# Conditional MoE layer with token scatter to per-expert DRAM regions, dynamic expert tiles and split float32r products, on hand-placed semaphores

A Trainium2 kernel in raw Bass, reviewed for correctness before it was run.

## The reference

~~~python
import numpy as np
import jax
import jax.numpy as jnp
def _softmax(x, axis=-1):
    return jax.nn.softmax(x, axis=axis)
def _gelu(x):
    return jax.nn.gelu(x, approximate=True)
def _silu(x):
    return jax.nn.silu(x)
def _sigmoid(x):
    return jax.nn.sigmoid(x)
def _layernorm(x, axis=-1, eps=1e-05):
    m = jnp.mean(x, axis=axis, keepdims=True)
    v = jnp.var(x, axis=axis, keepdims=True)
    return (x - m) / jnp.sqrt(v + eps)
def _scatter_add(tgt, idx, src, axis=0):
    return tgt.at[idx].add(src)
def _segment_sum(src, seg, n):
    return jax.ops.segment_sum(src, seg, n)
kernel_name = 'mk_cond_seq_d1_seqx_r8_09b598'
def setup_inputs(seed: int=0):
    np.random.seed(seed)
    _w = jnp.asarray
    def _rec_inputs():
        import jax
        import jax.numpy as jnp
        _rk = jax.random.key(seed)
        x = -0.0002928 + 1 * jax.random.normal(jax.random.fold_in(_rk, 1), (128, 32, 128), jnp.float32)
        _lenS = 32 - jax.random.randint(jax.random.fold_in(_rk, 7), (128,), 0, max(1, 32 // 4) + 1, jnp.int32)
        _lenS2 = 32 - jax.random.randint(jax.random.fold_in(_rk, 8), (128,), 0, max(1, 32 // 4) + 1, jnp.int32)
        itok_B_6_14 = jax.random.randint(jax.random.fold_in(_rk, 11), (128,), 6, 15, jnp.int32)
        return (x, itok_B_6_14)
    x, itok_B_6_14 = _rec_inputs()
    def _L0_cond_setup():
        import jax, jax.numpy as jnp
        import numpy as np
        D = 128
        E = 8
        FF = 512
        TOPK = 2
        S = 32
        SE = 64
        SH = 128
        B, T = (2, 256)
        def _forward(x, subject_ids, ln_g, ln_b, subj_emb, hyp_w1, hyp_b1, hyp_w2, hyp_b2, sty_w1, sty_b1, sty_w2, sty_b2, router_w, exp_w1, exp_b1, exp_w2, exp_b2):
            mu = x.mean(-1, keepdims=True)
            var = x.var(-1, keepdims=True)
            h = (x - mu) * jax.lax.rsqrt(var + 1e-05) * ln_g + ln_b
            m_t = h.mean(1, keepdims=True)
            v_t = h.var(1, keepdims=True)
            h_norm = (h - m_t) * jax.lax.rsqrt(v_t + 1e-08)
            se = subj_emb[subject_ids]
            hyp = jax.nn.relu(se @ hyp_w1 + hyp_b1) @ hyp_w2 + hyp_b2
            sty = jax.nn.relu(hyp @ sty_w1 + sty_b1) @ sty_w2 + sty_b2
            gamma, beta = jnp.split(sty, 2, axis=-1)
            gamma = jax.nn.softplus(gamma) + 1e-08
            h = h_norm * gamma[:, None, :] + beta[:, None, :]
            h_flat = h.reshape(-1, D)
            probs = jax.nn.softmax(h_flat @ router_w, axis=-1)
            gates, idx = jax.lax.top_k(probs, TOPK)
            gates = gates / gates.sum(-1, keepdims=True)
            N = h_flat.shape[0]
            combine = jnp.zeros((N, E), h_flat.dtype).at[jnp.arange(N)[:, None], idx].add(gates)
            hid = jax.nn.relu(jnp.einsum('nd,edf->nef', h_flat, exp_w1) + exp_b1)
            eout = jnp.einsum('nef,efd->ned', hid, exp_w2) + exp_b2
            y = jnp.einsum('ned,ne->nd', eout, combine)
            return x + y.reshape(x.shape)
        key = jax.random.key(seed)
        ks = jax.random.split(key, 16)
        n = lambda k, sh, s=0.02: jax.random.normal(k, sh, dtype=jnp.float32) * s
        return {'x': jax.random.normal(ks[0], (B, T, D), dtype=jnp.float32), 'subject_ids': jax.random.randint(ks[1], (B,), 0, S), 'ln_g': jnp.ones((D,), jnp.float32), 'ln_b': jnp.zeros((D,), jnp.float32), 'subj_emb': n(ks[2], (S, SE)), 'hyp_w1': n(ks[3], (SE, SH), 1.0 / np.sqrt(SE)), 'hyp_b1': jnp.zeros((SH,), jnp.float32), 'hyp_w2': n(ks[4], (SH, SH), 1.0 / np.sqrt(SH)), 'hyp_b2': jnp.zeros((SH,), jnp.float32), 'sty_w1': n(ks[5], (SH, SH // 2), 1.0 / np.sqrt(SH)), 'sty_b1': jnp.zeros((SH // 2,), jnp.float32), 'sty_w2': n(ks[6], (SH // 2, 2 * D), 1.0 / np.sqrt(SH // 2)), 'sty_b2': jnp.zeros((2 * D,), jnp.float32), 'router_w': n(ks[7], (D, E), 1.0 / np.sqrt(D)), 'exp_w1': n(ks[8], (E, D, FF), 1.0 / np.sqrt(D)), 'exp_b1': jnp.zeros((E, FF), jnp.float32), 'exp_w2': n(ks[9], (E, FF, D), 1.0 / np.sqrt(FF)), 'exp_b2': jnp.zeros((E, D), jnp.float32)}
    _L0_cond_all = _L0_cond_setup()
    _L0_cond_in = {k: v for k, v in _L0_cond_all.items() if k in ('ln_g', 'ln_b', 'subj_emb', 'hyp_w1', 'hyp_b1', 'hyp_w2', 'hyp_b2', 'sty_w1', 'sty_b1', 'sty_w2', 'sty_b2', 'router_w', 'exp_w1', 'exp_b1', 'exp_w2', 'exp_b2')}
    del _L0_cond_all
    return {'x': x, 'itok_B_6_14': itok_B_6_14, 'L0_cond_ln_g': _L0_cond_in['ln_g'], 'L0_cond_ln_b': _L0_cond_in['ln_b'], 'L0_cond_subj_emb': _L0_cond_in['subj_emb'], 'L0_cond_hyp_w1': _L0_cond_in['hyp_w1'], 'L0_cond_hyp_b1': _L0_cond_in['hyp_b1'], 'L0_cond_hyp_w2': _L0_cond_in['hyp_w2'], 'L0_cond_hyp_b2': _L0_cond_in['hyp_b2'], 'L0_cond_sty_w1': _L0_cond_in['sty_w1'], 'L0_cond_sty_b1': _L0_cond_in['sty_b1'], 'L0_cond_sty_w2': _L0_cond_in['sty_w2'], 'L0_cond_sty_b2': _L0_cond_in['sty_b2'], 'L0_cond_router_w': _L0_cond_in['router_w'], 'L0_cond_exp_w1': _L0_cond_in['exp_w1'], 'L0_cond_exp_b1': _L0_cond_in['exp_b1'], 'L0_cond_exp_w2': _L0_cond_in['exp_w2'], 'L0_cond_exp_b2': _L0_cond_in['exp_b2']}
def reference(x, itok_B_6_14, L0_cond_ln_g, L0_cond_ln_b, L0_cond_subj_emb, L0_cond_hyp_w1, L0_cond_hyp_b1, L0_cond_hyp_w2, L0_cond_hyp_b2, L0_cond_sty_w1, L0_cond_sty_b1, L0_cond_sty_w2, L0_cond_sty_b2, L0_cond_router_w, L0_cond_exp_w1, L0_cond_exp_b1, L0_cond_exp_w2, L0_cond_exp_b2):
    import jax
    import jax.numpy as jnp
    def _L0_cond_ref(x, subject_ids, ln_g, ln_b, subj_emb, hyp_w1, hyp_b1, hyp_w2, hyp_b2, sty_w1, sty_b1, sty_w2, sty_b2, router_w, exp_w1, exp_b1, exp_w2, exp_b2):
        import jax, jax.numpy as jnp
        import numpy as np
        D = 128
        E = 8
        FF = 512
        TOPK = 2
        S = 32
        SE = 64
        SH = 128
        B, T = (2, 256)
        def _forward(x, subject_ids, ln_g, ln_b, subj_emb, hyp_w1, hyp_b1, hyp_w2, hyp_b2, sty_w1, sty_b1, sty_w2, sty_b2, router_w, exp_w1, exp_b1, exp_w2, exp_b2):
            mu = x.mean(-1, keepdims=True)
            var = x.var(-1, keepdims=True)
            h = (x - mu) * jax.lax.rsqrt(var + 1e-05) * ln_g + ln_b
            m_t = h.mean(1, keepdims=True)
            v_t = h.var(1, keepdims=True)
            h_norm = (h - m_t) * jax.lax.rsqrt(v_t + 1e-08)
            se = subj_emb[subject_ids]
            hyp = jax.nn.relu(se @ hyp_w1 + hyp_b1) @ hyp_w2 + hyp_b2
            sty = jax.nn.relu(hyp @ sty_w1 + sty_b1) @ sty_w2 + sty_b2
            gamma, beta = jnp.split(sty, 2, axis=-1)
            gamma = jax.nn.softplus(gamma) + 1e-08
            h = h_norm * gamma[:, None, :] + beta[:, None, :]
            h_flat = h.reshape(-1, D)
            probs = jax.nn.softmax(h_flat @ router_w, axis=-1)
            gates, idx = jax.lax.top_k(probs, TOPK)
            gates = gates / gates.sum(-1, keepdims=True)
            N = h_flat.shape[0]
            combine = jnp.zeros((N, E), h_flat.dtype).at[jnp.arange(N)[:, None], idx].add(gates)
            hid = jax.nn.relu(jnp.einsum('nd,edf->nef', h_flat, exp_w1) + exp_b1)
            eout = jnp.einsum('nef,efd->ned', hid, exp_w2) + exp_b2
            y = jnp.einsum('ned,ne->nd', eout, combine)
            return x + y.reshape(x.shape)
        return _forward(x, subject_ids, ln_g, ln_b, subj_emb, hyp_w1, hyp_b1, hyp_w2, hyp_b2, sty_w1, sty_b1, sty_w2, sty_b2, router_w, exp_w1, exp_b1, exp_w2, exp_b2)
    x = _L0_cond_ref(x, itok_B_6_14, L0_cond_ln_g, L0_cond_ln_b, L0_cond_subj_emb, L0_cond_hyp_w1, L0_cond_hyp_b1, L0_cond_hyp_w2, L0_cond_hyp_b2, L0_cond_sty_w1, L0_cond_sty_b1, L0_cond_sty_w2, L0_cond_sty_b2, L0_cond_router_w, L0_cond_exp_w1, L0_cond_exp_b1, L0_cond_exp_w2, L0_cond_exp_b2)
    return x
_drawn_inputs = setup_inputs
def setup_inputs(seed=0):
    import zlib
    import numpy as np
    out = dict(_drawn_inputs(seed))
    spreads = {'L0_cond_ln_g': (1.0, 0.2),
     'L0_cond_ln_b': (0.0, 0.1),
     'L0_cond_hyp_b1': (0.0, 0.1),
     'L0_cond_hyp_b2': (0.0, 0.1),
     'L0_cond_sty_b1': (0.0, 0.1),
     'L0_cond_sty_b2': (0.0, 0.1),
     'L0_cond_exp_b1': (0.0, 0.1),
     'L0_cond_exp_b2': (0.0, 0.1)}
    factors = {}
    for name, (base, spread) in spreads.items():
        noise = np.random.default_rng([zlib.crc32(name.encode()), seed]).standard_normal(out[name].shape)
        drawn = base * np.exp(spread * noise) if base else spread * noise
        out[name] = jnp.asarray(drawn.astype(out[name].dtype))
    for name, factor in factors.items():
        out[name] = (out[name] * factor).astype(out[name].dtype)
    return out
~~~

## The kernel

A first version; none has passed the check yet.

The kernel normalises each token, modulates it with a subject style, routes it to two of eight experts, and scatters token rows with gate and return index into per-expert regions of a DRAM buffer. It then runs 39 tiles of 128 rows per half of the sequence, picking each tile's expert at run time. The expert products use float32r high and low parts to keep near-fp32 accuracy at the faster rate. Results are scattered back by token index and added to the input, with each engine running its own software-pipelined loop.

~~~python
import concourse.bass as bass
from concourse import mybir
from contextlib import ExitStack
B, T, D = 128, 32, 128
E, FF = 8, 512
SE, SH, S2 = 64, 128, 64
P = 128
FC = FF // P
TOPK = 2
GROUPS = 2
TG = T // GROUPS
CHUNK = 8
NCH = T // CHUNK
ROW = D + 2
MIN_TILES = TOPK * TG * B // P
TILES = MIN_TILES + E - 1
NT = GROUPS * TILES
REGION = TG * B + P
GROUP_ROWS = E * REGION + (E - 1) * P
NOWHERE = 1 << 20
RING = 8
EPS_LN, EPS_IN, EPS_SP = 1e-5, 1e-8, 1e-8
BIG = 1e30
def later(i, n):
    return i >= n if isinstance(i, int) else True
def each_tile(eng, n_tiles, whole, step):
    for k in range(min(RING, n_tiles)):
        step(0, k)
    if whole > 1:
        with eng.Fori(1, whole, 1) as turn:
            for k in range(RING):
                step(turn, k)
    for i in range(max(whole, 1) * RING, n_tiles):
        step(i // RING, i % RING)
def conditional_moe_kernel(nc, x, ids, ln_g, ln_b, subj_emb, hyp_w1, hyp_b1, hyp_w2, hyp_b2,
                           sty_w1, sty_b1, sty_w2, sty_b2, router_w, exp_w1, exp_b1, exp_w2, exp_b2, out):
    fp32, f32r, i32 = mybir.dt.float32, mybir.dt.float32r, mybir.dt.int32
    ALU, ACT, AX = mybir.AluOpType, mybir.ActivationFunctionType, mybir.AxisListType
    ctx = ExitStack()
    with ctx:
        def sb(name, shape, dt=fp32):
            return ctx.enter_context(nc.sbuf_tensor(name, shape, dt))
        def sem(name):
            return ctx.enter_context(nc.semaphore(name))
        rows = nc.dram_tensor("rows", [GROUPS * GROUP_ROWS, ROW], fp32, kind="Internal").ap()
        results = nc.dram_tensor("results", [TOPK * B * T, D], fp32, kind="Internal").ap()
        X = sb("X", [P, T, D])
        Z = sb("Z", [P, T, D])
        Q = sb("Q", [P, T, D])
        H = sb("H", [P, T, ROW])
        raw1 = H[:, :, :].rearrange("p t r -> p (t r)")[:, 0:E * FF]
        raw2 = Z[:, :, :].rearrange("p t d -> p (t d)")
        rawb = Q[:, :, :].rearrange("p t d -> p (t d)")
        W1h, W1l, W2h, W2l = (sb(n, [P, E * FF], f32r) for n in ("W1h", "W1l", "W2h", "W2l"))
        BIAS = sb("BIAS", [P, E * FF], f32r)
        pick1 = sb("pick1", [P, P], f32r)
        pick2 = sb("pick2", [P, P], f32r)
        pickf = sb("pickf", [P, 2, P])
        ident = sb("ident", [P, P])
        lower = sb("lower", [P, P])
        ones = sb("ones", [P, 2 * P])
        filling = sb("filling", [P, ROW])
        idx = sb("idx", [P, 1], i32)
        se = sb("se", [P, SE])
        seT = sb("seT", [SE, P])
        hyp1T = sb("hyp1T", [SH, P])
        hyp2T = sb("hyp2T", [SH, P])
        sty1T = sb("sty1T", [S2, P])
        w_hyp1 = sb("w_hyp1", [SE, SH])
        w_hyp2 = sb("w_hyp2", [SH, SH])
        w_sty1 = sb("w_sty1", [SH, S2])
        w_sty2 = sb("w_sty2", [S2, 2 * D])
        b_hyp1 = sb("b_hyp1", [SH, 1])
        b_hyp2 = sb("b_hyp2", [SH, 1])
        b_sty1 = sb("b_sty1", [S2, 1])
        b_sty2 = sb("b_sty2", [1, 2 * D])
        w_router = sb("w_router", [D, E])
        gB = sb("gB", [P, D])
        bB = sb("bB", [P, D])
        stats = sb("stats", [P, T, 6])
        st = sb("st", [P, 5, T])
        gam = sb("gam", [P, 4, D])
        co = sb("co", [P, 10, D])
        mk = sb("mk", [P, TOPK, T * E])
        rt = sb("rt", [P, 6, T * E])
        rs = sb("rs", [P, 8, T])
        gate = sb("gate", [P, TOPK, T])
        tie = sb("tie", [P, E])
        tie_i = sb("tie_i", [P, E], i32)
        both = sb("both", [P, GROUPS * E * TG])
        scan = sb("scan", [P, 1 + GROUPS * E * TG])
        cnt = sb("cnt", [P, 4, GROUPS * E])
        first = sb("first", [P, GROUPS * E])
        first_i = sb("first_i", [P, GROUPS * E], i32)
        place = sb("place", [P, TOPK, T], i32)
        tt = sb("tt", [1, 6, GROUPS * E])
        tt_i = sb("tt_i", [1, 2, GROUPS * E], i32)
        tw = sb("tw", [1, 3, TILES * E])
        at = sb("at", [1, TILES])
        at_i = sb("at_i", [1, TILES], i32)
        tn = sb("tn", [1, 4, TILES])
        row_of = sb("row_of", [1, NT], i32)
        expert_of = sb("expert_of", [1, NT], i32)
        fill_at = sb("fill_at", [1, GROUPS * E], i32)
        tile_in = sb("tile_in", [P, RING, ROW])
        hTh, hTl = sb("hTh", [P, 2, P], f32r), sb("hTl", [P, 2, P], f32r)
        hid = sb("hid", [P, 2, FF])
        gTh, gTl = sb("gTh", [P, 2, FF], f32r), sb("gTl", [P, 2, FF], f32r)
        y = sb("y", [P, 4, D])
        ps = ctx.enter_context(nc.psum_tensor("ps", [P, 8, 512], fp32))
        pSeT, pHyp1, pHyp2, pSty1 = ps[0:SE, 0, 0:P], ps[0:SH, 0, P:2 * P], ps[0:SH, 0, 2 * P:3 * P], ps[0:S2, 0, 3 * P:4 * P]
        pSty = ps[:, 1, 0:2 * D]
        pMean, pVar = ps[:, 2, :], ps[:, 3, :]
        pLogit = ps[:, 1, 2 * D:2 * D + T * E]
        pCount = ps[:, 0, 0:2 * GROUPS * E]
        pHT = [ps[:, 4 + n, :] for n in range(4)]
        pHid, pGT = [ps[:, n, :] for n in range(2)], [ps[:, 2 + n, :] for n in range(2)]
        pTile, pY = [ps[:, 4 + n, 0:P] for n in range(2)], [ps[:, 6 + n, 0:D] for n in range(2)]
        x_in = [sem(f"x_in{c}") for c in range(NCH)]
        ids_in, se_in, style_in, norm_in = sem("ids_in"), sem("se_in"), sem("style_in"), sem("norm_in")
        stage_in = [sem(f"stage_in{n}") for n in range(3)]
        consts, bias_zero = sem("consts"), sem("bias_zero")
        pool_step, dve_step, act_step = sem("pool_step"), sem("dve_step"), sem("act_step")
        seT_ps, seT_sb, hyp1_ps, hyp1_sb, hyp2_ps, hyp2_sb, sty1_ps, sty1_sb, sty_ps = (
            sem(n) for n in ("seT_ps", "seT_sb", "hyp1_ps", "hyp1_sb", "hyp2_ps", "hyp2_sb", "sty1_ps", "sty1_sb", "sty_ps"))
        gamma_ln = sem("gamma_ln")
        var_ready, sd_ready, z_ready, mean_ps = sem("var_ready"), sem("sd_ready"), sem("z_ready"), sem("mean_ps")
        zc_ready, sq_ready, var_ps, vt_ready, sdt_ready = (
            sem(n) for n in ("zc_ready", "sq_ready", "var_ps", "vt_ready", "sdt_ready"))
        h_ready, hT_ps, hT_sb, logit_ps = sem("h_ready"), sem("hT_ps"), sem("hT_sb"), sem("logit_ps")
        d_ready, exp_ready, runs_ready, count_ps = sem("d_ready"), sem("exp_ready"), sem("runs_ready"), sem("count_ps")
        place_ready, gate_ready, fill_ready, tiles_ready = (
            sem(n) for n in ("place_ready", "gate_ready", "fill_ready", "tiles_ready"))
        w_hi, w_lo = sem("w_hi"), sem("w_lo")
        sent = [[sem(f"sent{c}_{k}") for k in range(TOPK)] for c in range(NCH)]
        filled = [sem(f"filled{g}") for g in range(GROUPS)]
        loaded = [sem(f"loaded{n}") for n in range(RING)]
        returned = [sem(f"returned{n}") for n in range(4)]
        to_return = sem("to_return")
        tile_ps, tile_hi, tile_lo = sem("tile_ps"), sem("tile_hi"), sem("tile_lo")
        hid_ps, hid_sb, g_ps, g_hi, g_lo, y_ps, y_sb = (
            sem(n) for n in ("hid_ps", "hid_sb", "g_ps", "g_hi", "g_lo", "y_ps", "y_sb"))
        back_in = [[sem(f"back{c}_{k}") for k in range(TOPK)] for c in range(NCH)]
        out_ready, out_done = sem("out_ready"), sem("out_done")
        block = ctx.enter_context(nc.Block())
        def times_returned(turn, k):
            return 16 * (2 * turn + k // 4 + 1)
        @block.sync
        def _(sp):
            for c in range(NCH):
                sp.dma_start(X[:, c * CHUNK:(c + 1) * CHUNK, :], x[:, c * CHUNK:(c + 1) * CHUNK, :]).then_inc(x_in[c], 16)
            sp.dma_start(raw1.rearrange("d (e f) -> d e f", e=E), exp_w1.rearrange("e d f -> d e f")).then_inc(stage_in[0], 16)
            sp.wait_ge(h_ready, T // 4)
            sp.dma_start(raw2.rearrange("p (n d) -> p n d", d=D),
                         exp_w2.rearrange("e (c p) d -> p (e c) d", p=P)).then_inc(stage_in[1], 16)
            sp.wait_ge(consts, 1)
            sp.wait_ge(fill_ready, 1)
            for g in range(GROUPS):
                for n in range(E - 1):
                    r = g * GROUP_ROWS + E * REGION + n * P
                    sp.dma_start(rows[r:r + P, :], filling[:, :]).then_inc(filled[g], 16)
                for e in range(E):
                    j = g * E + e
                    r = sp.value_load(fill_at[0:1, j:j + 1], min_val=0, max_val=GROUPS * GROUP_ROWS - P)
                    sp.dma_start(rows[bass.ds(r, P), :], filling[:, :]).then_inc(filled[g], 16)
            sp.wait_ge(bias_zero, 1)
            for r in (0, 32):
                sp.dma_start(rawb[r:r + 1, :], exp_b1.rearrange("(a e) f -> a (e f)", a=1)).then_inc(stage_in[2], 16)
            for r in (64, 96):
                sp.dma_start(rawb[r:r + 1, :].rearrange("a (e f) -> a e f", e=E)[:, :, 0:D],
                             exp_b2.rearrange("(a e) d -> a e d", a=1)).then_inc(stage_in[2], 16)
            sp.wait_ge(tiles_ready, 1)
            def load(turn, k):
                i = turn * RING + k
                r = sp.value_load(row_of[0:1, bass.ds(i, 1)], min_val=0, max_val=GROUPS * GROUP_ROWS - P)
                if later(turn, 1):
                    sp.wait_ge(returned[k % 4], times_returned(turn - 1, k))
                sp.dma_start(tile_in[:, k, :], rows[bass.ds(r, P), :]).then_inc(loaded[k], 16)
            def group_written(g):
                for c in range(g * NCH // GROUPS, (g + 1) * NCH // GROUPS):
                    for k in range(TOPK):
                        sp.wait_ge(sent[c][k], 16 * CHUNK)
                sp.wait_ge(filled[g], 16 * (2 * E - 1))
            group_written(0)
            for k in range(RING):
                load(0, k)
            with sp.Fori(1, TILES // RING, 1) as turn:
                for k in range(RING):
                    load(turn, k)
            for i in range(TILES // RING * RING, TILES):
                load(i // RING, i % RING)
            group_written(1)
            whole = -(-TILES // RING)
            for i in range(TILES, whole * RING):
                load(i // RING, i % RING)
            with sp.Fori(whole, NT // RING, 1) as turn:
                for k in range(RING):
                    load(turn, k)
            for i in range(NT // RING * RING, NT):
                load(i // RING, i % RING)
            for n in range(4):
                sp.wait_ge(returned[n], 16 * len(range(n, NT, 4)))
            res = results.rearrange("(k b t) d -> k b t d", k=TOPK, b=B)
            for c in range(NCH):
                t = slice(c * CHUNK, (c + 1) * CHUNK)
                sp.dma_start(Z[:, t, :], res[0][:, t, :]).then_inc(back_in[c][0], 16)
                sp.dma_start(Q[:, t, :], res[1][:, t, :]).then_inc(back_in[c][1], 16)
            for c in range(NCH):
                t = slice(c * CHUNK, (c + 1) * CHUNK)
                sp.wait_ge(out_ready, c + 1)
                sp.dma_start(out[:, t, :], X[:, t, :]).then_inc(out_done, 16)
            sp.wait_ge(out_done, 16 * NCH)
        @block.gpsimd
        def _(pool):
            steps = [0]
            def settle(ins):
                steps[0] += 1
                ins.then_inc(pool_step, 1)
                pool.wait_ge(pool_step, steps[0])
            pool.wait_ge(ids_in, 16)
            pool.indirect_dma_start(out=se[:, :], out_offset=None, in_=subj_emb[:, :],
                                    in_offset=bass.IndirectOffsetOnAxis(ap=idx[:, 0:1], axis=0)).then_inc(se_in, 16)
            pool.memset(ident[:, :], 0.0)
            pool.memset(lower[:, :], 1.0)
            pool.memset(ones[:, :], 1.0)
            pool.memset(scan[:, 0:1], 0.0)
            pool.memset(pickf[:, :, :], 0.0)
            settle(pool.memset(filling[:, :], 0.0))
            for r in (0, 32):
                settle(pool.memset(pickf[r:r + 1, 0, :], 1.0))
            for r in (64, 96):
                settle(pool.memset(pickf[r:r + 1, 1, :], 1.0))
            pool.iota(filling[:, D + 1:D + 2].bitcast(i32), [[0, 1]], base=NOWHERE, channel_multiplier=0)
            pool.affine_select(out=ident[:, :], in_=ident[:, :], compare_op=ALU.not_equal, fill=1.0,
                               base=0, pattern=[[-1, P]], channel_multiplier=1)
            pool.affine_select(out=lower[:, :], in_=lower[:, :], compare_op=ALU.is_gt, fill=0.0,
                               base=0, pattern=[[1, P]], channel_multiplier=-1)
            pool.iota(at_i[:, :], [[P, TILES]], base=0, channel_multiplier=0)
            pool.iota(first_i[:, :], [[GROUP_ROWS, GROUPS], [REGION, E]], base=-1, channel_multiplier=0)
            settle(pool.iota(tie_i[:, :], [[-1, E]], base=E, channel_multiplier=0))
            pool.tensor_copy(at[:, :], at_i[:, :])
            pool.tensor_copy(first[:, :], first_i[:, :])
            pool.tensor_copy(pick1[:, :], pickf[:, 0, :])
            pool.tensor_copy(pick2[:, :], pickf[:, 1, :])
            pool.tensor_copy(tie[:, :], tie_i[:, :]).then_inc(consts, 1)
            pool.wait_ge(w_hi, 1)
            pool.tensor_tensor(W1l[:, :], raw1, W1h[:, :].bitcast(fp32), ALU.subtract).then_inc(w_lo, 1)
            pool.wait_ge(w_lo, 1)
            settle(pool.iota(H[:, :, D + 1:D + 2].bitcast(i32), [[1, T], [0, 1]], base=0, channel_multiplier=T))
            def send(c, k):
                for t in range(c * CHUNK, (c + 1) * CHUNK):
                    pool.indirect_dma_start(out=rows[:, :], out_offset=bass.IndirectOffsetOnAxis(ap=place[:, k, t:t + 1], axis=0),
                                            in_=H[:, t, :], in_offset=None).then_inc(sent[c][k], 16)
            def turn_over(c):
                pool.wait_ge(sent[c][0], 16 * CHUNK)
                t = slice(c * CHUNK, (c + 1) * CHUNK)
                pool.iota(H[:, t, D + 1:D + 2].bitcast(i32), [[1, CHUNK], [0, 1]], base=B * T + c * CHUNK, channel_multiplier=T)
                settle(pool.tensor_copy(H[:, t, D:D + 1], gate[:, 1, t].rearrange("p (t a) -> p t a", a=1)))
            def give_back(turn, k):
                i = turn * RING + k
                pool.wait_ge(y_sb, i + 1)
                pool.sem_inc(to_return, 1)
                pool.indirect_dma_start(out=results[:, :],
                                        out_offset=bass.IndirectOffsetOnAxis(ap=tile_in[:, k, D + 1:D + 2].bitcast(i32), axis=0),
                                        in_=y[:, k % 4, :], in_offset=None,
                                        bounds_check=limit, oob_is_err=False).then_inc(returned[k % 4], 16)
            pool.wait_ge(h_ready, T // 4)
            pool.wait_ge(place_ready, 2)
            pool.wait_ge(gate_ready, 1)
            per = NCH // GROUPS
            for g in range(GROUPS):
                for c in range(g * per, (g + 1) * per):
                    send(c, 0)
                for c in range(g * per, (g + 1) * per):
                    turn_over(c)
                    send(c, 1)
            limit = pool.to_reg(TOPK * B * T - 1)
            each_tile(pool, NT, NT // RING, give_back)
        @block.scalar
        def _(act):
            act.dma_start(idx[:, :], ids.rearrange("(b a) -> b a", a=1)).then_inc(ids_in, 16)
            act.dma_start(w_hyp1[:, :], hyp_w1).then_inc(style_in, 16)
            act.dma_start(w_hyp2[:, :], hyp_w2).then_inc(style_in, 16)
            act.dma_start(w_sty1[:, :], sty_w1).then_inc(style_in, 16)
            act.dma_start(w_sty2[:, :], sty_w2).then_inc(style_in, 16)
            act.dma_start(b_hyp1[:, :], hyp_b1.rearrange("(b a) -> b a", a=1)).then_inc(style_in, 16)
            act.dma_start(b_hyp2[:, :], hyp_b2.rearrange("(b a) -> b a", a=1)).then_inc(style_in, 16)
            act.dma_start(b_sty1[:, :], sty_b1.rearrange("(b a) -> b a", a=1)).then_inc(style_in, 16)
            act.dma_start(b_sty2[:, :], sty_b2.rearrange("(a b) -> a b", a=1)).then_inc(style_in, 16)
            act.dma_start(w_router[:, :], router_w).then_inc(norm_in, 16)
            act.dma_start(gB[:, :], ln_g.rearrange("(a b) -> a b", a=1).to_broadcast([P, D])).then_inc(norm_in, 16)
            act.dma_start(bB[:, :], ln_b.rearrange("(a b) -> a b", a=1).to_broadcast([P, D])).then_inc(norm_in, 16)
            act.wait_ge(style_in, 16 * 8)
            act.wait_ge(hyp1_ps, 1)
            act.activation(hyp1T[:, :], pHyp1, ACT.Relu, bias=b_hyp1[:, :]).then_inc(hyp1_sb, 1)
            act.wait_ge(hyp2_ps, 1)
            act.activation(hyp2T[:, :], pHyp2, ACT.Identity, bias=b_hyp2[:, :]).then_inc(hyp2_sb, 1)
            act.wait_ge(sty1_ps, 1)
            act.activation(sty1T[:, :], pSty1, ACT.Relu, bias=b_sty1[:, :]).then_inc(sty1_sb, 1)
            act.wait_ge(sty_ps, 1)
            act.activation(gam[:, 0, :], pSty[:, 0:D], ACT.Abs).then_inc(act_step, 1)
            act.wait_ge(act_step, 1)
            act.activation(gam[:, 1, :], gam[:, 0, :], ACT.Exp, scale=-1.0).then_inc(act_step, 1)
            act.wait_ge(act_step, 2)
            act.activation(gam[:, 2, :], gam[:, 1, :], ACT.Ln, bias=1.0).then_inc(gamma_ln, 1)
            for c in range(NCH):
                t = slice(c * CHUNK, (c + 1) * CHUNK)
                act.wait_ge(var_ready, c + 1)
                act.activation(st[:, 2, t], st[:, 1, t], ACT.Sqrt).then_inc(sd_ready, 1)
            act.wait_ge(stage_in[0], 16)
            act.activation(W1h[:, :], raw1, ACT.Copy).then_inc(w_hi, 1)
            for n in range(T // 4):
                act.wait_ge(zc_ready, n + 1)
                act.activation(Q[:, 4 * n:4 * n + 4, :], Q[:, 4 * n:4 * n + 4, :], ACT.Square).then_inc(sq_ready, 1)
            act.wait_ge(vt_ready, 1)
            act.activation(co[:, 3, :], co[:, 2, :], ACT.Sqrt).then_inc(sdt_ready, 1)
            act.wait_ge(var_ps, 1)
            for n in range(T // 4):
                act.wait_ge(hT_ps, n + 1)
                act.activation(Q[:, 4 * n:4 * n + 4, :], pHT[n % 4].rearrange("p (t d) -> p t d", d=P), ACT.Copy).then_inc(hT_sb, 1)
            act.wait_ge(d_ready, 1)
            act.activation(rt[:, 1, :], rt[:, 0, :], ACT.Exp).then_inc(exp_ready, 1)
            act.wait_ge(stage_in[1], 16)
            act.activation(W2h[:, :], raw2, ACT.Copy).then_inc(w_hi, 1)
            act.wait_ge(stage_in[2], 16 * 4)
            act.activation(BIAS[:, :], rawb, ACT.Copy).then_inc(w_hi, 1)
            def step(turn, k):
                i = turn * RING + k
                if later(i, 0) and (not isinstance(i, int) or i < NT):
                    act.wait_ge(tile_ps, i + 1)
                    if later(i, 2):
                        act.wait_ge(hid_ps, i - 1)
                    act.activation(hTh[:, k % 2, :], pTile[k % 2], ACT.Copy).then_inc(tile_hi, 1)
                if later(i, 1) and (not isinstance(i, int) or i - 1 < NT):
                    act.wait_ge(hid_ps, i)
                    if later(i, 3):
                        act.wait_ge(g_ps, i - 2)
                    act.activation(hid[:, (k - 1) % 2, :], pHid[(k - 1) % 2], ACT.Relu).then_inc(hid_sb, 1)
                if later(i, 2) and (not isinstance(i, int) or i - 2 < NT):
                    act.wait_ge(g_ps, i - 1)
                    if later(i, 4):
                        act.wait_ge(y_ps, i - 3)
                    act.activation(gTh[:, k % 2, :], pGT[k % 2], ACT.Copy).then_inc(g_hi, 1)
            each_tile(act, NT + 2, NT // RING, step)
        @block.vector
        def _(dve):
            steps = [0]
            def settle(ins):
                steps[0] += 1
                ins.then_inc(dve_step, 1)
                dve.wait_ge(dve_step, steps[0])
            def over_t(ap, n):
                return ap.rearrange("p (a d) -> p a d", a=1).to_broadcast([P, n, D])
            def over_e(ap):
                return ap.rearrange("p (t a) -> p t a", a=1).to_broadcast([P, T, E])
            V = nc.vector
            MEAN, VAR, SD, RSD, TMP = range(5)
            def layer_stats(c):
                dve.wait_ge(x_in[c], 16)
                for t in range(c * CHUNK, (c + 1) * CHUNK):
                    last = V.bn_stats(stats[:, t, :], X[:, t, :])
                settle(last)
                t = slice(c * CHUNK, (c + 1) * CHUNK)
                me, mo, ve, vo = (stats[:, t, n] for n in (1, 4, 2, 5))
                V.tensor_tensor(st[:, MEAN, t], me, mo, ALU.add)
                V.tensor_tensor(st[:, VAR, t], ve, vo, ALU.add)
                settle(V.tensor_tensor(st[:, TMP, t], me, mo, ALU.subtract))
                V.tensor_scalar(st[:, MEAN, t], st[:, MEAN, t], 0.5, None, ALU.mult)
                V.tensor_scalar(st[:, VAR, t], st[:, VAR, t], 1.0 / D, EPS_LN, ALU.mult, ALU.add)
                settle(V.scalar_tensor_tensor(st[:, TMP, t], st[:, TMP, t], 0.25, st[:, TMP, t], ALU.mult, ALU.mult))
                V.tensor_tensor(st[:, VAR, t], st[:, VAR, t], st[:, TMP, t], ALU.add).then_inc(var_ready, 1)
            def layer_norm(c):
                t = slice(c * CHUNK, (c + 1) * CHUNK)
                dve.wait_ge(sd_ready, c + 1)
                settle(V.reciprocal(st[:, RSD, t], st[:, SD, t]))
                for t in range(c * CHUNK, (c + 1) * CHUNK):
                    last = V.tensor_scalar(Z[:, t, :], X[:, t, :], st[:, MEAN, t:t + 1], st[:, RSD, t:t + 1], ALU.subtract, ALU.mult)
                last.then_inc(z_ready, 1)
            dve.wait_ge(se_in, 16)
            dve.wait_ge(seT_ps, 1)
            V.tensor_copy(seT[:, :], pSeT).then_inc(seT_sb, 1)
            for c in range(NCH + 1):
                if c < NCH:
                    layer_stats(c)
                if c >= 1:
                    layer_norm(c - 1)
            dve.wait_ge(gamma_ln, 1)
            settle(V.scalar_tensor_tensor(gam[:, 3, :], pSty[:, 0:D], 0.0, gam[:, 2, :], ALU.max, ALU.add))
            settle(V.tensor_scalar(gam[:, 3, :], gam[:, 3, :], EPS_SP, None, ALU.add))
            MZ, VZ, VT, SDT, RT, GG, MT, G2, A, C = range(10)
            dve.wait_ge(norm_in, 16 * 3)
            V.tensor_tensor(co[:, G2, :], gB[:, :], gB[:, :], ALU.mult)
            V.tensor_tensor(co[:, GG, :], gB[:, :], gam[:, 3, :], ALU.mult)
            dve.wait_ge(mean_ps, 1)
            settle(V.tensor_reduce(co[:, MZ, :], pMean.rearrange("p (t d) -> p d t", d=D), AX.X, ALU.add))
            settle(V.tensor_scalar(co[:, MZ, :], co[:, MZ, :], 1.0 / T, None, ALU.mult))
            for n in range(T // 4):
                V.tensor_tensor(Q[:, 4 * n:4 * n + 4, :], Z[:, 4 * n:4 * n + 4, :], over_t(co[:, MZ, :], 4), ALU.subtract).then_inc(zc_ready, 1)
            settle(V.tensor_tensor(co[:, MT, :], co[:, MZ, :], gB[:, :], ALU.mult))
            settle(V.tensor_tensor(co[:, MT, :], co[:, MT, :], bB[:, :], ALU.add))
            settle(V.tensor_tensor(co[:, MT, :], bB[:, :], co[:, MT, :], ALU.subtract))
            V.tensor_tensor(co[:, MT, :], co[:, MT, :], gam[:, 3, :], ALU.mult)
            dve.wait_ge(var_ps, 1)
            settle(V.tensor_reduce(co[:, VZ, :], pVar.rearrange("p (t d) -> p d t", d=D), AX.X, ALU.add))
            settle(V.scalar_tensor_tensor(co[:, VT, :], co[:, VZ, :], 1.0 / T, co[:, G2, :], ALU.mult, ALU.mult))
            V.tensor_scalar(co[:, VT, :], co[:, VT, :], EPS_IN, None, ALU.add).then_inc(vt_ready, 1)
            dve.wait_ge(sdt_ready, 1)
            settle(V.reciprocal(co[:, RT, :], co[:, SDT, :]))
            V.tensor_tensor(co[:, A, :], co[:, GG, :], co[:, RT, :], ALU.mult)
            settle(V.tensor_tensor(co[:, C, :], co[:, MT, :], co[:, RT, :], ALU.mult))
            settle(V.tensor_tensor(co[:, C, :], co[:, C, :], pSty[:, D:2 * D], ALU.add))
            dve.wait_ge(w_lo, 1)
            for n in range(T // 4):
                t = slice(4 * n, 4 * n + 4)
                settle(V.tensor_tensor(H[:, t, 0:D], Z[:, t, :], over_t(co[:, A, :], 4), ALU.mult))
                V.tensor_tensor(H[:, t, 0:D], H[:, t, 0:D], over_t(co[:, C, :], 4), ALU.add).then_inc(h_ready, 1)
            D0, EX, S0, D1, GE, PR = range(6)
            te = lambda ap: ap.rearrange("p (t e) -> p t e", e=E)
            tie_bc = tie[:, :].rearrange("p (a e) -> p a e", a=1).to_broadcast([P, T, E])
            dve.wait_ge(consts, 1)
            dve.wait_ge(logit_ps, 1)
            settle(V.tensor_reduce(rs[:, 0, :], te(pLogit), AX.X, ALU.max))
            V.tensor_tensor(te(rt[:, D0, :]), te(pLogit), over_e(rs[:, 0, :]), ALU.subtract).then_inc(d_ready, 1)
            dve.wait_ge(d_ready, 1)
            settle(V.scalar_tensor_tensor(te(rt[:, S0, :]), te(rt[:, D0, :]), 0.0, tie_bc, ALU.is_ge, ALU.mult))
            settle(V.tensor_reduce(rs[:, 1, :], te(rt[:, S0, :]), AX.X, ALU.max))
            settle(V.tensor_tensor(te(mk[:, 0, :]), te(rt[:, S0, :]), over_e(rs[:, 1, :]), ALU.is_equal))
            settle(V.scalar_tensor_tensor(rt[:, D1, :], mk[:, 0, :], -BIG, rt[:, D0, :], ALU.mult, ALU.add))
            settle(V.tensor_reduce(rs[:, 2, :], te(rt[:, D1, :]), AX.X, ALU.max))
            settle(V.tensor_tensor(te(rt[:, GE, :]), te(rt[:, D1, :]), over_e(rs[:, 2, :]), ALU.is_ge))
            settle(V.tensor_tensor(te(rt[:, GE, :]), te(rt[:, GE, :]), tie_bc, ALU.mult))
            settle(V.tensor_reduce(rs[:, 3, :], te(rt[:, GE, :]), AX.X, ALU.max))
            settle(V.tensor_tensor(te(mk[:, 1, :]), te(rt[:, GE, :]), over_e(rs[:, 3, :]), ALU.is_equal))
            gte = lambda ap: ap.rearrange("p (g t e) -> p g t e", g=GROUPS, e=E)
            get = lambda ap: ap.rearrange("p (g e t) -> p g t e", g=GROUPS, e=E)
            settle(V.tensor_tensor(get(both[:, :]), gte(mk[:, 0, :]), gte(mk[:, 1, :]), ALU.add))
            settle(V.tensor_tensor_scan(scan[:, 1:], ones[:, :], both[:, :], 0.0, ALU.mult, ALU.add))
            ends, starts = scan[:, TG:GROUPS * E * TG + 1:TG], scan[:, 0:GROUPS * E * TG:TG]
            V.tensor_tensor(cnt[:, 0, :], ends, starts, ALU.subtract).then_inc(runs_ready, 1)
            settle(V.tensor_tensor(cnt[:, 1, :], first[:, :], starts, ALU.subtract))
            dve.wait_ge(count_ps, 1)
            settle(V.tensor_tensor(cnt[:, 1, :], cnt[:, 1, :], pCount[:, 0:GROUPS * E], ALU.add))
            settle(V.tensor_tensor(both[:, :].rearrange("p (j t) -> p j t", t=TG), scan[:, 1:].rearrange("p (j t) -> p j t", t=TG),
                                   cnt[:, 1, :].rearrange("p (j a) -> p j a", a=1).to_broadcast([P, GROUPS * E, TG]), ALU.add))
            for k in range(TOPK):
                settle(V.tensor_tensor(gte(rt[:, S0, :]), get(both[:, :]), gte(mk[:, k, :]), ALU.mult))
                settle(V.tensor_reduce(rs[:, 6, :], te(rt[:, S0, :]), AX.X, ALU.add))
                V.tensor_copy(place[:, k, :], rs[:, 6, :]).then_inc(place_ready, 1)
                dve.wait_ge(place_ready, k + 1)
            dve.wait_ge(exp_ready, 1)
            settle(V.tensor_reduce(rs[:, 4, :], te(rt[:, EX, :]), AX.X, ALU.add))
            settle(V.reciprocal(rs[:, 5, :], rs[:, 4, :]))
            settle(V.tensor_tensor(te(rt[:, PR, :]), te(rt[:, EX, :]), over_e(rs[:, 5, :]), ALU.mult))
            for k in range(TOPK):
                settle(V.tensor_tensor(rt[:, S0, :], rt[:, PR, :], mk[:, k, :], ALU.mult))
                settle(V.tensor_reduce(gate[:, k, :], te(rt[:, S0, :]), AX.X, ALU.add))
            settle(V.tensor_tensor(rs[:, 6, :], gate[:, 0, :], gate[:, 1, :], ALU.add))
            settle(V.reciprocal(rs[:, 7, :], rs[:, 6, :]))
            V.tensor_tensor(gate[:, 1, :], gate[:, 1, :], rs[:, 7, :], ALU.mult)
            V.tensor_tensor(H[:, :, D], gate[:, 0, :], rs[:, 7, :], ALU.mult).then_inc(gate_ready, 1)
            total = pCount[0:1, GROUPS * E:2 * GROUPS * E]
            settle(V.scalar_tensor_tensor(tt[:, 5, :], first[0:1, :], 1.0, total, ALU.add, ALU.add))
            V.tensor_copy(fill_at[:, :], tt[:, 5, :]).then_inc(fill_ready, 1)
            settle(V.tensor_scalar(tt[:, 0, :], total, float(P - 1), None, ALU.add))
            settle(V.tensor_copy(tt_i[:, 0, :], tt[:, 0, :]))
            settle(V.tensor_scalar(tt_i[:, 1, :], tt_i[:, 0, :], P.bit_length() - 1, P.bit_length() - 1,
                                   ALU.logical_shift_right, ALU.logical_shift_left))
            settle(V.tensor_copy(tt[:, 2, :], tt_i[:, 1, :]))
            for g in range(GROUPS):
                j = slice(g * E, (g + 1) * E)
                settle(V.tensor_tensor_scan(tt[:, 3, j], ones[0:1, 0:E], tt[:, 2, j], 0.0, ALU.mult, ALU.add))
            settle(V.tensor_scalar(tt[:, 4, :], tt[:, 2, :], -1.0, float(REGION), ALU.mult, ALU.add))
            for g in range(GROUPS):
                z = slice(g * E + E - 1, g * E + E)
                settle(V.scalar_tensor_tensor(tt[:, 4, z], tt[:, 3, z], float(-P * MIN_TILES), tt[:, 4, z], ALU.add, ALU.add))
            for g in range(GROUPS):
                j = slice(g * E, (g + 1) * E)
                ie = lambda ap: ap.rearrange("p (i e) -> p i e", e=E)
                per_tile = at[:, :].rearrange("p (i a) -> p i a", a=1).to_broadcast([1, TILES, E])
                per_expert = lambda n: tt[:, n, j].rearrange("p (a e) -> p a e", a=1).to_broadcast([1, TILES, E])
                settle(V.tensor_tensor(ie(tw[:, 0, :]), per_tile, per_expert(3), ALU.is_ge))
                settle(V.tensor_tensor(ie(tw[:, 1, :]), ie(tw[:, 0, :]), per_expert(4), ALU.mult))
                settle(V.tensor_reduce(tn[:, 0, :], ie(tw[:, 0, :]), AX.X, ALU.add))
                settle(V.tensor_reduce(tn[:, 1, :], ie(tw[:, 1, :]), AX.X, ALU.add))
                tiles = slice(g * TILES, (g + 1) * TILES)
                V.tensor_scalar(tn[:, 2, :], tn[:, 0, :], float(E - 1), float(FF), ALU.min, ALU.mult)
                settle(V.scalar_tensor_tensor(tn[:, 3, :], tn[:, 1, :], float(g * GROUP_ROWS), at[:, :], ALU.add, ALU.add))
                V.tensor_copy(expert_of[:, tiles], tn[:, 2, :])
                last = V.tensor_copy(row_of[:, tiles], tn[:, 3, :])
                settle(last)
            V.tensor_copy(tn[:, 0, 0:1], tn[:, 1, 0:1]).then_inc(tiles_ready, 1)
            dve.wait_ge(w_hi, 2)
            V.tensor_tensor(W2l[:, :], raw2, W2h[:, :].bitcast(fp32), ALU.subtract).then_inc(w_lo, 1)
            V.memset(rawb, 0.0).then_inc(bias_zero, 1)
            dve.wait_ge(w_hi, 3)
            for r in (32, 96):
                V.tensor_tensor(BIAS[r:r + 1, :], rawb[r:r + 1, :], BIAS[r:r + 1, :].bitcast(fp32), ALU.subtract).then_inc(w_lo, 1)
            def step(turn, k):
                i = turn * RING + k
                if not isinstance(i, int) or i < NT:
                    dve.wait_ge(tile_hi, i + 1)
                    V.tensor_tensor(hTl[:, k % 2, :], pTile[k % 2], hTh[:, k % 2, :].bitcast(fp32), ALU.subtract).then_inc(tile_lo, 1)
                if later(i, 2) and (not isinstance(i, int) or i - 2 < NT):
                    dve.wait_ge(g_hi, i - 1)
                    V.tensor_tensor(gTl[:, k % 2, :], pGT[k % 2], gTh[:, k % 2, :].bitcast(fp32), ALU.subtract).then_inc(g_lo, 1)
                if later(i, 3):
                    m = k - 3
                    dve.wait_ge(y_ps, i - 2)
                    if later(i, 7):
                        dve.wait_ge(returned[m % 4], 16 * (2 * turn + (m + 8) // 4 - 2))
                    V.tensor_scalar(y[:, m % 4, :], pY[m % 2], tile_in[:, m % RING, D:D + 1], None, ALU.mult).then_inc(y_sb, 1)
            each_tile(dve, NT + 3, NT // RING, step)
            for c in range(NCH):
                t = slice(c * CHUNK, (c + 1) * CHUNK)
                dve.wait_ge(back_in[c][0], 16)
                dve.wait_ge(back_in[c][1], 16)
                settle(V.tensor_tensor(Z[:, t, :], Z[:, t, :], Q[:, t, :], ALU.add))
                V.tensor_tensor(X[:, t, :], X[:, t, :], Z[:, t, :], ALU.add).then_inc(out_ready, 1)
        @block.tensor
        def _(pe):
            mm = nc.tensor.matmul
            pe.wait_ge(consts, 1)
            pe.wait_ge(se_in, 16)
            nc.tensor.transpose(pSeT, se[:, :], ident[:, :]).then_inc(seT_ps, 1)
            pe.wait_ge(style_in, 16 * 8)
            pe.wait_ge(seT_sb, 1)
            mm(pHyp1, w_hyp1[:, :], seT[:, :], start=True, stop=True).then_inc(hyp1_ps, 1)
            pe.wait_ge(hyp1_sb, 1)
            mm(pHyp2, w_hyp2[:, :], hyp1T[:, :], start=True, stop=True).then_inc(hyp2_ps, 1)
            pe.wait_ge(hyp2_sb, 1)
            mm(pSty1, w_sty1[:, :], hyp2T[:, :], start=True, stop=True).then_inc(sty1_ps, 1)
            pe.wait_ge(sty1_sb, 1)
            mm(pSty, sty1T[:, :], w_sty2[:, :], start=True, stop=False)
            mm(pSty, ones[0:1, 0:P], b_sty2[:, :], start=False, stop=True).then_inc(sty_ps, 1)
            for n in range(T // 4):
                pe.wait_ge(z_ready, 4 * n // CHUNK + 1)
                last = mm(pMean, ident[:, :], Z[:, 4 * n:4 * n + 4, :].rearrange("p t d -> p (t d)"), start=(n == 0), stop=(n == T // 4 - 1))
            last.then_inc(mean_ps, 1)
            for n in range(T // 4):
                pe.wait_ge(sq_ready, n + 1)
                last = mm(pVar, ident[:, :], Q[:, 4 * n:4 * n + 4, :].rearrange("p t d -> p (t d)"), start=(n == 0), stop=(n == T // 4 - 1))
            last.then_inc(var_ps, 1)
            pe.wait_ge(norm_in, 16 * 3)
            for n in range(T // 4 + 1):
                if n < T // 4:
                    pe.wait_ge(h_ready, n + 1)
                    if n >= 4:
                        pe.wait_ge(hT_sb, n - 3)
                    for a in range(4):
                        last = nc.tensor.transpose(pHT[n % 4][:, a * P:(a + 1) * P], H[:, 4 * n + a, 0:D], ident[:, :])
                    last.then_inc(hT_ps, 1)
                if n >= 1:
                    pe.wait_ge(hT_sb, n)
                    for t in range(4 * n - 4, 4 * n):
                        last = mm(pLogit[:, t * E:(t + 1) * E], Q[:, t, :], w_router[:, :], start=True, stop=True)
            last.then_inc(logit_ps, 1)
            pe.wait_ge(runs_ready, 1)
            mm(pCount[:, 0:GROUPS * E], lower[:, :], cnt[:, 0, :], start=True, stop=True)
            mm(pCount[:, GROUPS * E:], ones[:, 0:P], cnt[:, 0, :], start=True, stop=True).then_inc(count_ps, 1)
            pe.wait_ge(tiles_ready, 1)
            pe.wait_ge(w_hi, 3)
            pe.wait_ge(w_lo, 4)
            def weights_of(i):
                return pe.value_load(expert_of[0:1, bass.ds(i, 1)], min_val=0, max_val=(E - 1) * FF)
            def turn_rows(turn, k):
                i = turn * RING + k
                pe.wait_ge(loaded[k], 16 * (turn + 1))
                if later(i, 2):
                    pe.wait_ge(tile_lo, i - 1)
                nc.tensor.transpose(pTile[k % 2], tile_in[:, k, 0:D], ident[:, :]).then_inc(tile_ps, 1)
            def first_product(i, k):
                w = weights_of(i)
                if later(i, 2):
                    pe.wait_ge(hid_sb, i - 1)
                mm(pHid[k % 2], pick1[:, :], BIAS[:, bass.ds(w, FF)], start=True, stop=False)
                pe.wait_ge(tile_hi, i + 1)
                mm(pHid[k % 2], hTh[:, k % 2, :], W1h[:, bass.ds(w, FF)], start=False, stop=False)
                mm(pHid[k % 2], hTh[:, k % 2, :], W1l[:, bass.ds(w, FF)], start=False, stop=False)
                pe.wait_ge(tile_lo, i + 1)
                mm(pHid[k % 2], hTl[:, k % 2, :], W1h[:, bass.ds(w, FF)], start=False, stop=True).then_inc(hid_ps, 1)
            def turn_hidden(i, k):
                pe.wait_ge(hid_sb, i + 1)
                if later(i, 2):
                    pe.wait_ge(g_lo, i - 1)
                for c in range(FC):
                    last = nc.tensor.transpose(pGT[k % 2][:, c * P:(c + 1) * P], hid[:, k % 2, c * P:(c + 1) * P], ident[:, :])
                last.then_inc(g_ps, 1)
            def second_product(i, k):
                w = weights_of(i)
                if later(i, 2):
                    pe.wait_ge(y_sb, i - 1)
                mm(pY[k % 2], pick2[:, :], BIAS[:, bass.ds(w, D)], start=True, stop=False)
                pe.wait_ge(g_hi, i + 1)
                for c in range(FC):
                    f = slice(c * P, (c + 1) * P)
                    mm(pY[k % 2], gTh[:, k % 2, f], W2h[:, bass.ds(w + c * D, D)], start=False, stop=False)
                    mm(pY[k % 2], gTh[:, k % 2, f], W2l[:, bass.ds(w + c * D, D)], start=False, stop=False)
                pe.wait_ge(g_lo, i + 1)
                for c in range(FC):
                    f = slice(c * P, (c + 1) * P)
                    last = mm(pY[k % 2], gTl[:, k % 2, f], W2h[:, bass.ds(w + c * D, D)], start=False, stop=(c == FC - 1))
                last.then_inc(y_ps, 1)
            def step(turn, k):
                i = turn * RING + k
                if not isinstance(i, int) or i < NT:
                    turn_rows(turn, k)
                if later(i, 1) and (not isinstance(i, int) or i - 1 < NT):
                    first_product(i - 1, k - 1)
                if later(i, 2) and (not isinstance(i, int) or i - 2 < NT):
                    turn_hidden(i - 2, k)
                if later(i, 3):
                    second_product(i - 3, k - 3)
            each_tile(pe, NT + 3, NT // RING, step)
_INS = ['x', 'itok_B_6_14', 'L0_cond_ln_g', 'L0_cond_ln_b', 'L0_cond_subj_emb', 'L0_cond_hyp_w1', 'L0_cond_hyp_b1',
        'L0_cond_hyp_w2', 'L0_cond_hyp_b2', 'L0_cond_sty_w1', 'L0_cond_sty_b1', 'L0_cond_sty_w2', 'L0_cond_sty_b2',
        'L0_cond_router_w', 'L0_cond_exp_w1', 'L0_cond_exp_b1', 'L0_cond_exp_w2', 'L0_cond_exp_b2']
def kernel(**inputs):
    import numpy as _np
    import concourse.bacc as _bacc
    from concourse import mybir as _mybir
    from concourse.bass_utils import run_bass_kernel_spmd as _run
    nc = _bacc.Bacc("TRN2", target_bir_lowering=False, num_devices=1)
    arrays, args = {}, []
    for name in _INS:
        a = _np.ascontiguousarray(inputs[name])
        arrays[f"in_{name}_dram"] = a
        args.append(nc.dram_tensor(f"in_{name}_dram", a.shape, _mybir.dt.from_np(a.dtype), kind="ExternalInput").ap())
    args.append(nc.dram_tensor("out_0_dram", (B, T, D), _mybir.dt.float32, kind="ExternalOutput").ap())
    conditional_moe_kernel(nc, *args)
    r = _run(nc, [arrays], core_ids=[0])
    return r.results[0]["out_0_dram"]
~~~

## The check

The check is the build for the chip, then a run in the instruction-level simulator with its race detector on. The run must end, and the outputs must be finite and agree with the reference within bounds. The ways it can end:

A. it passes
B. a data race: two accesses to the same memory (SBUF, PSUM or DRAM) that nothing orders, a PSUM bank conflict among them
C. a semaphore race: a wait that different increments can meet, or an increment or clear that is not ordered with a wait and can change what the wait sees
D. deadlock or hang: instructions wait on each other for ever, whether the build finds the cycle, the simulator stops, or the run times out
E. NaN or inf turns up in an output or on the way
F. wrong values: finite, but they differ from the reference by more than the check allows
G. a read of memory that was never written or still holds another tile's data, or an access out of bounds
H. the build refuses the kernel: no space, an operand or instruction that the hardware rules do not allow, or a check of the builder such as low-precision accumulation
I. the chip stops the program with an error

## The review, before the run

**Space.** `X`, `Z`, `Q`, `H`, four weight arrays and `BIAS` take 147,712 bytes per partition. The rest takes about 58,500, for a total near 206,300. The Trainium skill's SBUF page leaves about 208 KiB (212,992), so it fits with little room. `ps` takes all eight banks.

**Reused buffers.**
- `raw1` lies in `H`. Pool subtracts after `w_hi` 1, and DVE writes `H` only after `dve.wait_ge(w_lo, 1)`.
- `raw2` lies in `Z`. SP loads it after `h_ready` 8, past every DVE read; DVE passed `mean_ps` earlier, so PE is done too.
- `rawb` lies in `Q`. The memset follows `logit_ps`, and the bias DMAs follow `bias_zero`.
- The final loads into `Z` and `Q` follow all `returned` waits.

**Semaphore counts.**
- `style_in` has 8 DMAs, `norm_in` 3, `stage_in[2]` 4, `filled[g]` 7+8=15 and `sent[c][k]` 8. Every wait is for the full total.
- `w_lo` has two producers, but DVE increments only after waiting for Pool's increment. PE waits for all 4.
- `returned[n]` gets 20, 20, 19 and 19 DMAs. DVE waits for tile j-4 before writing `y` for tile j, so only one is in flight per semaphore. `2 * turn + (m + 8) // 4 - 2` equals j//4, also for negative `m`.
- SP's `times_returned(turn - 1, k)` is the count through the tile that last held that ring slot.

**Main loop.** NT=78 and whole=9. The rolled turns 1 to 8 end at tile 71; the tails reach 80 on PE and DVE and 79 on ACT, with matching guards.
- PE reuses `pTile` after `tile_lo` i-1, `pHid` after `hid_sb`, `pGT` after `g_lo`, and `pY` after `y_sb`, always two tiles back.
- ACT overwrites `hTh` after `hid_ps` i-1, which implies that DVE finished reading that slot. `hTl` and `gTl` are covered transitively.
- Each wait in PE step i needs work that earlier PE steps, or its own earlier part, enable. No cycle appears. Pool issues all sends before returns, and SP's first ring needs no return.

**PSUM banks.** ACT reads `pTile` and `pGT` before DVE does (`tile_hi`, `g_hi`). Logits share bank 1 with `pSty`, whose last read precedes `h_ready`. `total` in bank 0 is read before `tiles_ready`. No two engines meet unordered in a bank. Per the skill's PSUM page `start` clears bits, not data, so neighbouring logit columns survive.

**Placement.** `first` starts at -1 and the scan is inclusive, so places are zero-based. `lower` keeps col > p, an exclusive prefix. Counts sum to 4096 per group, so tiles number between 32 and 39. Spare tiles land at `E*REGION + at - 4096`, which is n*128 for n from 0 to 6, all filled. Filling starts at the expert's count and spans 128 rows, so every loaded row is written. The largest row is 36,480, equal to the declared maximum. Filler index 1<<20 exceeds `limit` and is skipped; every result row is written once.

**Same-engine hazards.** DVE dependencies go through `settle` or an explicit wait; unsettled writes (`GG`, `A`, `tn[:, 2, :]`) have a settled instruction before their read. Pool settles its iota and copy before each scatter.

**Numerics.** The variance formula suits `bn_stats` returning count times variance. Softplus, tie order, gate normalisation and the omitted low-times-low product are sound. Each float32r operand has a producer that writes float32r.

**Least trust.** The DRAM buffer `rows` is written by many unordered indirect scatters and dynamic fills while SP reads group 0 tiles. Nothing orders group 1 sends against the first ring of group 0 loads (tiles 0 to 7). Their addresses are disjoint, since regions are 2176 rows and groups 18,304, so this is safe if the detector sees real addresses. `results` has the same shape of risk. Builder acceptance comes next: `value_load` at a register index, and the two-dimensional `iota` pattern into flat `first_i`. Neither shows a rule broken.

Chances: A 50%, B 15%, C 3%, D 5%, E 2%, F 5%, G 4%, H 15%, I 1%.

Forecast: A

## The result

The version passed the check.

## Why

The one result shown is a pass. No earlier try and no run with a part left out is printed. What follows is read from the code, and every "would have" below is not run.

**Ring slots of `tile_in`.** Tile i = 8·turn + k reuses the slot of tile i−8. SP waits `returned[k % 4]` for `16 * (2 * turn + k // 4 + 1)`, called with `turn - 1`. For tile 8 this is 16, the return of tile 0. For tile 12 it is 32 on the same semaphore, the return of tile 4. A return follows `y_sb`, so PE and DVE have finished with the slot too. Without the `+ 1`, tile 8 would wait for 0 and could overwrite the index column while the scatter still read it.

**Slots of `y`.** DVE waits for `2 * turn + (m + 8) // 4 - 2` returns, which is j//4 for tile j. For tile 4 that is one, tile 0's return. At turn 1, k = 0, m is −3 and j is 5. The wait is again for one return, on `returned[1]`, which is tile 1's. A count one return too low in the rolled part would have released the slot too soon.

**The second send from `H`.** `turn_over` rewrites the gate and index columns only after `pool.wait_ge(sent[c][0], 16 * CHUNK)`, the full total for eight scatters. A smaller total could let the first copy carry the second copy's index.

**Rows that are loaded.** Expert regions start 2176 rows apart. A group has at most 2048 rows for one expert, and 128 rows of filling follow the count. Spare tiles map to `E*REGION + at - 4096`, offsets 0 to 768 past the regions, and the seven static fills cover exactly those. `group_written` waits for 32 scatters in a group and for `16 * (2 * E - 1)` on `filled[g]`. One fill fewer could have left rows that a tile can load unwritten.

**Overlaid buffers.** `raw1` lies in `H`, and DVE writes `H` after `dve.wait_ge(w_lo, 1)`, which follows both readers. `raw2` is loaded into `Z` after `h_ready` 8. The bias rows enter `Q` after `bias_zero`, itself after `logit_ps`.

**PSUM.** `pTile`, `pHid`, `pGT` and `pY` alternate between two banks each. PE refills each after `tile_lo`, `hid_sb`, `g_lo` or `y_sb` for the tile two back. ACT and DVE read `pTile` and `pGT` in turn because of `tile_hi` and `g_hi`. The many `start=True` logit products share bank 1 safely: the Trainium skill's page "PSUM — Partial Sum Buffer" says a start clears bits over the bank but not the data, and none of these groups adds a second product.

**Progress.** Pool issues both groups' sends before its first return, so SP's wait for group 1 does not depend on SP's own later loads. Had the sends of group 1 come after the returns, SP would stop at `group_written(1)` once 39 tiles were loaded. Pool's returns would then wait on a tile never loaded.

**Not settled.** The pass does not show how the detector treats scatters to `rows` and `results`: by real rows, or not at all between unordered DMAs. It does not show the margin of error, or how close any pair of router scores came.

## On a chip

A simulator pass leaves open whether near-tied experts are ranked the same on a chip. The Trainium skill's page "ScalarE: Activation LUTs" gives `Sqrt` and `Exp` as table fits with a measured error, and `Sqrt` feeds the normalised rows that the router scores. The unordered scatters rest on disjoint rows in the code alone; no chip run is shown.

## The review in hindsight

The forecast was right. Three of its steps hold when recounted: working the `returned` counts out to j//4, negative `m` included; splitting the rolled turns from the tails for 78 tiles; and showing that every loaded row has been written. The last of these answered the unwritten-read risk for `rows` with numbers, down to the largest row 36,480 against the declared maximum.

One place stayed open. For `rows` the review wrote that it is "safe if the detector sees real addresses", so that doubt hung on the tool, not on the code. The disjointness already followed from the 18,304-row groups, the 2176-row regions and, inside a region, the prefix counts under Placement. The pass fits that but does not show how the detector judged it.

The bank paragraph also holds a flat "No two engines meet unordered in a bank" with few of the pairs written out. In the main loop PE's refills are ordered by `tile_lo`, `hid_sb`, `g_lo` and `y_sb`, which the review had listed there.

## What to carry to other kernels

In a hand-synchronised pipeline with a ring, write each wait as a count for a concrete tile, for the first turn, a rolled turn with a negative slot offset, and the tail. Where several DMAs are in flight on one semaphore, wait for their full total: the Trainium skill's page "DMA: Bandwidth & Descriptors" says an intermediate value does not tell which bytes have landed. Where tiles are picked at run time from a scratch buffer, list every address a tile can load, spare tiles included, and find the write that covers it.
